# A change to a kernel

A Trainium2 kernel in raw Bass. Each change is traced through the code before it is run; then its result is given, and at the end why.

## The inputs

From the reference program:

~~~python
kernel_name = 'mk_adj_preln_d2_adj_r2_2c888b'
_drawn_inputs = setup_inputs
def setup_inputs(seed: int=0):
    np.random.seed(seed)
    _w = jnp.asarray
    def _rec_inputs():
        import jax
        import jax.numpy as jnp
        _gk = jax.random.key(seed)
        x = -0.001003 + 1 * jax.random.normal(jax.random.fold_in(_gk, 1), (6144, 128), jnp.float32)
        _a = jax.random.bernoulli(jax.random.fold_in(_gk, 2), 0.000325521, (6144, 6144))
        adj = _a.astype(jnp.int32)
        return (x, adj)
    x, adj = _rec_inputs()
    def _L0_gnn_setup():
        import jax, jax.numpy as jnp
        import numpy as np
        M = 6144
        N = 6144
        D = 128
        TEMPERATURE = 0.07
        NEG_PAD = jnp.float32(-2 ** 32 + 1)
        key = jax.random.key(seed)
        k1, k2, k3, k4 = jax.random.split(key, 4)
        xx_anchor = jax.random.normal(k1, (M, D), dtype=jnp.float32)
        inp = jax.random.normal(k2, (N, D), dtype=jnp.float32)
        adj = (jax.random.uniform(k3, (M, N)) < 0.002).astype(jnp.int32)
        limit = jnp.sqrt(6.0 / (D + D)).astype(jnp.float32)
        weight = jax.random.uniform(k4, (D, D), minval=-limit, maxval=limit, dtype=jnp.float32)
        return {'xx_anchor': xx_anchor, 'input': inp, 'adj': adj, 'weight': weight}
    _L0_gnn_all = _L0_gnn_setup()
    _L0_gnn_in = {k: v for k, v in _L0_gnn_all.items() if k in ('input', 'weight')}
    del _L0_gnn_all
    def _L1_gnn_setup():
        import jax, jax.numpy as jnp
        import numpy as np
        N = 4096
        IN = 128
        OUT = 128
        THR = 0.0001
        ALPHA = 0.2
        NEG = -1000000000.0
        key = jax.random.key(seed)
        k1, k2, k3, k4 = jax.random.split(key, 4)
        inp = jax.random.normal(k1, (N, IN), jnp.float32)
        W = jax.random.normal(k2, (IN, OUT), jnp.float32) * (1.414 * np.sqrt(2.0 / (IN + OUT)))
        a = jax.random.normal(k3, (2 * OUT, 1), jnp.float32) * (1.414 * np.sqrt(2.0 / (2 * OUT + 1)))
        adj = jax.random.randint(k4, (N, N), 0, 2, jnp.int32)
        return {'input': inp, 'W': W, 'a': a, 'adj': adj, 'M': N}
    _L1_gnn_all = _L1_gnn_setup()
    _L1_gnn_in = {k: v for k, v in _L1_gnn_all.items() if k in ('W', 'a')}
    del _L1_gnn_all
    return {'x': x, 'adj': adj, 'L0_gnn_input': _L0_gnn_in['input'], 'L0_gnn_weight': _L0_gnn_in['weight'], 'L1_gnn_W': _L1_gnn_in['W'], 'L1_gnn_a': _L1_gnn_in['a']}
def setup_inputs(seed=0):
    import zlib
    import numpy as np
    out = dict(_drawn_inputs(seed))
    spreads = {}
    factors = {}
    for name, (base, spread) in spreads.items():
        noise = np.random.default_rng([zlib.crc32(name.encode()), seed]).standard_normal(out[name].shape)
        drawn = base * np.exp(spread * noise) if base else spread * noise
        out[name] = jnp.asarray(drawn.astype(out[name].dtype))
    for name, factor in factors.items():
        out[name] = (out[name] * factor).astype(out[name].dtype)
    return out
~~~

## The kernel

This version passes the check below. Parts that the changes do not touch are left out, as marked.

~~~python
import concourse.bass as bass
from concourse import mybir
import itertools
from contextlib import ExitStack
F32 = mybir.dt.float32
BF16 = mybir.dt.bfloat16
I32 = mybir.dt.int32
U32 = mybir.dt.uint32
U8 = mybir.dt.uint8
F8 = mybir.dt.float8e4
ALU = mybir.AluOpType
ACT = mybir.ActivationFunctionType
AX = mybir.AxisListType.X
P = 128
EPS = 1e-5
TEMPERATURE = 0.07
# ... lines 17 to 44 left out
def dense_path(nc, x, adj, inp, w0, w1, a, out):
    N, D = x.shape
    T = N // P
    C = 512
    NC = N // C
    Q = C // P
# ... lines 51 to 54 left out
    with ExitStack() as ctx:
        def sb(name, shape, dt=F32):
            return ctx.enter_context(nc.sbuf_tensor("d_" + name, shape, dt))
        def sem(name):
            return ctx.enter_context(nc.semaphore("d_" + name))
        x_all = sb("x_all", [P, T, D])
# ... lines 61 to 71 left out
        ident = sb("ident", [P, P])
        zero_c = sb("zero_c", [P, 1])
# ... lines 74 to 79 left out
        hid = sb("hid", [P, D])
        hid_t = sb("hid_t", [P, P])
        proj_t = sb("proj_t", [P, P])
        src_all = sb("src_all", [P, T])
# ... lines 84 to 103 left out
        with nc.Block() as block:
            @block.sync
            def _(sp):
                sp.dma_start(x_all[:], x_v).then_inc(loaded, 16)
                sp.dma_start(values[:], inp_v).then_inc(loaded, 16)
                sp.dma_start(w_sb[:, 0, :], w0).then_inc(loaded, 16)
                sp.dma_start(w_sb[:, 1, :], w1).then_inc(loaded, 16)
                sp.dma_start(a_sb[:], a_v, allow_slow_non_contiguous=True).then_inc(loaded, 16)
                sp.wait_ge(loaded, 80)
            @block.gpsimd
            def _(pool):
                pool.memset(ident[:], 0.0).then_inc(ident_z, 1)
# ... lines 116 to 118 left out
                pool.affine_select(out=ident[:], in_=ident[:], compare_op=ALU.not_equal, fill=1.0, base=0,
                                   pattern=[[-1, P]], channel_multiplier=1).then_inc(ident_r, 1)
# ... lines 121 to 138 left out
        with nc.Block() as block:
            key_loaded, key_turned, key_kept = sem("key_loaded"), sem("key_turned"), sem("key_kept")
            @block.sync
            def _(sp):
                sp.sem_inc(key_turned, 1)
                with sp.Fori(0, T) as t:
                    sp.wait_ge(key_turned, t + 1)
                    sp.dma_start(key_in[:], inp_v[:, t, :]).then_inc(key_loaded, 16)
            @block.tensor
            def _(pe):
                pe.wait_ge(ident_r, 1)
                pe.sem_inc(key_kept, 1)
                with pe.Fori(0, T) as t:
                    pe.wait_ge(key_loaded, t * 16 + 16)
                    pe.wait_ge(key_kept, t + 1)
                    nc.tensor.transpose(tp_ps[0][:, 0:P], key_in[:], ident[:]).then_inc(key_turned, 1)
            @block.scalar
            def _(act):
                with act.Fori(0, T) as t:
                    act.wait_ge(key_turned, t + 2)
                    nc.scalar.copy(keys_t[:, bass.ds(t * P, P)], tp_ps[0][:, 0:P]).then_inc(key_kept, 1)
        def attention(layer):
# ... lines 161 to 169 left out
            z_r, e_r, row_done = lsem("z_r"), lsem("e_r"), lsem("row_done")
            with nc.Block() as block:
                @block.sync
                def _(sp):
                    sp.sem_inc(adj_used, 1)
                    with sp.Fori(0, T) as t:
                        sp.wait_ge(adj_used, t + 1)
                        sp.dma_start(adj_sb[:], adj[bass.ds(t * P, P), :]).then_inc(adj_loaded, 16)
# ... lines 178 to 187 left out
                def _(dve):
                    link = Chain(dve, chain)
                    with dve.Fori(0, T) as t:
# ... lines 191 to 222 left out
                        nc.vector.tensor_scalar(scores[:], scores[:], row_max[:], None,
                                                ALU.subtract).then_inc(centred, 1)
# ... lines 225 to 238 left out
                        else:
                            link(nc.vector.scalar_tensor_tensor(z[:], out_ps[:, 0:D], factor[:], values[:, t, :],
                                                                ALU.mult, ALU.add))
                            nc.vector.tensor_scalar(zneg[:], z[:], 0.0, None, ALU.min).then_inc(z_r, 1)
                            link(nc.vector.tensor_scalar(z[:], z[:], 0.0, -1.0, ALU.max, ALU.add))
                            dve.wait_ge(e_r, t + 1)
# ... lines 245 to 249 left out
                def _(act):
                    with act.Fori(0, T) as t:
                        if layer == 0:
                            act.wait_ge(hid_turned, t + 1)
                            nc.scalar.copy(hid_t[:], sm_ps[:, 0:P]).then_inc(hid_kept, 1)
                            act.wait_ge(proj_r, t + 1)
                            nc.scalar.copy(proj_t[:], sm_ps[:, P:2 * P]).then_inc(proj_kept, 1)
                        act.wait_ge(centred, t + 1)
                        nc.scalar.activation(scores[:], scores[:], ACT.Exp, bias=zero_c[:],
                                             scale=1.0 if layer else 1.0 / TEMPERATURE,
                                             accum_out=row_sum[:]).then_inc(exp_r, 1)
                        for c in range(NC):
                            act.wait_ge(turned, t * NC + (c + 1))
                            nc.scalar.copy(p_t[:, c % 2, :], tp_ps[c % 2][:]).then_inc(turned_kept, 1)
                        if layer:
                            act.wait_ge(z_r, t + 1)
                            nc.scalar.activation(zneg[:], zneg[:], ACT.Exp, bias=zero_c[:], scale=1.0).then_inc(e_r, 1)
                @block.tensor
                def _(pe):
# ... lines 269 to 275 left out
                    with pe.Fori(0, T) as t:
                        if layer == 0:
                            pe.wait_ge(hid_r, t + 1)
                            nc.tensor.transpose(sm_ps[:, 0:P], hid[:], ident[:]).then_inc(hid_turned, 1)
# ... lines 280 to 311 left out
        with nc.Block() as block:
            @block.vector
            def _(dve):
                link = Chain(dve, chain)
                with dve.Fori(0, T) as t:
                    layer_norm_relu(link, x_all[:, t, :]).then_inc(hid_r, 1)
# ... lines 318 to 323 left out
            def _(pe):
                pe.wait_ge(bcast_r, 1)
                pe.sem_inc(valid_kept, 1)
                with pe.Fori(0, T) as t:
                    pe.wait_ge(hid_r, t + 1)
                    nc.tensor.transpose(tp_ps[0][:, 0:P], hid[:], ident[:]).then_inc(hid_turned, 1)
# ... lines 330 to 340 left out
            def _(act):
                with act.Fori(0, T) as t:
                    act.wait_ge(hid_turned, t + 1)
                    nc.scalar.copy(hid_t[:], tp_ps[0][:, 0:P]).then_inc(hid_kept, 1)
                    act.wait_ge(both_r, t + 1)
                    nc.scalar.copy(values[:, t, :], tp_ps[1][:, 0:P]).then_inc(both_kept, 1)
                    nc.scalar.copy(proj_t[:], tp_ps[1][:, P:2 * P]).then_inc(both_kept, 1)
                    act.wait_ge(parts_r, t + 1)
                    nc.scalar.copy(keys_t[:, bass.ds(t * P, P)], sm_ps[:, 0:P]).then_inc(parts_kept, 1)
                    nc.scalar.copy(src_all[:, bass.ds(t, 1)], sm_ps[:, 2 * P:2 * P + 1]).then_inc(parts_kept, 1)
# ... lines 351 to 353 left out
        with nc.Block() as block:
            @block.sync
            def _(sp):
                sp.dma_start(out_v, x_all[:]).then_inc(stored, 16)
                sp.wait_ge(stored, 16)
def fast_path(nc, x, adj, inp, w0, w1, a, out, overflow):
    N, D = x.shape
    T = N // P
    B = 4
# ... lines 363 to 366 left out
    FOLD = 512
    BLOCKS = N // FOLD
    G = 3
# ... lines 370 to 375 left out
    SLOTS = 16
    BG = B * G
    LW = 2 * SLOTS + 1
    LP = LW + 1
    REC = D + 3
# ... lines 381 to 384 left out
    PIECES = 3
    RW = PIECES * SLOTS
    GAP = 512.0
    Q = 8
# ... lines 389 to 403 left out
    with ctx:
        def sb(name, shape, dt=F32):
            return ctx.enter_context(nc.sbuf_tensor(name, shape, dt))
# ... lines 407 to 410 left out
        x_all = sb("x_all", [P, T, D])
# ... lines 412 to 417 left out
        E = [E0[:]] + [arena[:, i * T * REC:(i + 1) * T * REC].rearrange("p (t c) -> p t c", c=REC) for i in range(2)]
# ... lines 419 to 424 left out
        src_all = sb("src_all", [P, T])
        pen_all = sb("pen_all", [P, T, SLOTS], BF16)
# ... lines 427 to 436 left out
        above = sb("above", [P, G, B, SLOTS])
# ... lines 438 to 442 left out
        over_end = sb("over_end", [P, BG])
        over = sb("over", [P, 4])
        over1 = sb("over1", [P, 1])
        below = sb("below", [P, BG, P], BF16)
        pick = sb("pick", [P, BG, 2, SLOTS])
        idx_f = sb("idx_f", [P, BG])
        spare_row = sb("spare_row", [P, B, G])
        no_edge = sb("no_edge", [P, BG])
        X = sb("X", [P, 2, BG, D])
        no_row = sb("no_row", [P, B, P])
        g_r = sb("g_r", [P, B, D])
        g3 = sb("g3", [P, PIECES, B, D], BF16)
        hx = sb("hx", [P, B, D])
        hx_t = sb("hx_t", [P, B, P])
        hid = sb("hid", [P, B, D])
        hid_t = sb("hid_t", [P, B, P])
        RTp = sb("RTp", [P, BG, P])
        s_e = sb("s_e", [P, 2, BG])
        s_w = sb("s_w", [P, BG])
        s3 = sb("s3", [P, BG, PIECES], BF16)
        pick3 = sb("pick3", [P, BG, PIECES, SLOTS], BF16)
        sc = sb("sc", [P, B, SLOTS])
        ex = sb("ex", [P, B, SLOTS])
        mi = sb("mi", [P, B, 2])
        mi_w = sb("mi_w", [P, B, 2])
        mi3 = sb("mi3", [P, B, PIECES, 2], BF16)
        mie = sb("mie", [P, BG, 2])
        d_e = sb("d_e", [P, BG])
        x_e = sb("x_e", [P, BG])
# ... lines 472 to 483 left out
        shift_x = sb("shift_x", [P, T])
        hs = sb("hs", [P, 2, B, REC])
        hs_b = hs[:].rearrange("p q b c -> p (q b c)").bitcast(BF16).rearrange("p (q b c) -> p q b c", q=2, b=B)
        cap = sb("cap", [P, B])
# ... lines 488 to 493 stand in the diff
        tri_le = sb("tri_le", [P, P], BF16)
        bits = sb("bits", [P, BLOCKS, P], BF16)
        key_one = sb("key_one", [P, P], BF16)
        key_add = sb("key_add", [P, FOLD], BF16)
        iota_b = sb("iota_b", [P, P], BF16)
        slot_of = sb("slot_of", [P, BG, SLOTS], BF16)
        half_c = sb("half_c", [P, 1])
        zero_c = sb("zero_c", [P, 1])
# ... lines 502 to 506 left out
        K = [bank("K0"), bank("K1")]
# ... lines 508 to 530 left out
        hid_r, hid_turned, hid_kept, h_r, h_kept, rec_r = (sem(s) for s in (
            "hid_r", "hid_turned", "hid_kept", "h_r", "h_kept", "rec_r"))
        table_stored = [sem("table_stored0"), sem("table_stored1")]
        hx_r, hx_turned, hx_kept, g_made, g_high, g3_r = (sem(s) for s in (
            "hx_r", "hx_turned", "hx_kept", "g_made", "g_high", "g3_r"))
# ... lines 536 to 544 stand in the diff
            return bass.ds(FROM[b] * G, SIZES[b] * G)
        def wait(eng, s, value):
            if value > 0:
                eng.wait_ge(s, value)
        def x_of(b):
# ... lines 550 to 552 left out
        p_e = SB[:, 288:288 + BG]
# ... lines 554 to 557 left out
        def cols(bank_, b):
            return bank_[:, 0:SIZES[b] * D].rearrange("p (b m) -> p b m", m=D)
        def quads(bank_):
            return bank_[:].rearrange("p (b m) -> p b m", b=B)
        X_flat = X[:].rearrange("p q e d -> p (q e d)")
# ... lines 563 to 570 stand in the diff
        cand_w = cand[:].rearrange("p b l e -> p (b l e)")
        above_w = above[:].rearrange("p g b s -> p (g b s)")
        sm = code_f[:, 112:112 + B]
        sc2, vm2, ex2 = (cand_w[:, i * Q * SLOTS:(i + 1) * Q * SLOTS].rearrange("p (t s) -> p t s", s=SLOTS)
                         for i in range(3))
        pk, pk_w = (above_w[:, i * Q * 3:(i + 1) * Q * 3].rearrange("p (t k) -> p t k", k=3) for i in range(2))
        pk3 = above_w[:, 48:48 + Q * PK // 2].bitcast(BF16).rearrange("p (t k) -> p t k", k=PK)
# ... lines 578 to 580 left out
        nval, sm2 = code_f[:, 80:80 + Q], code_f[:, 96:96 + Q]
        RPARTS = [sum((SIZES[k] * G + 3) // 4 for k in range(b)) for b in range(NB + 1)]
        def parts_of(b):
            return RPARTS[b + 1] - RPARTS[b]
        S2 = [W0, W1]
        S3 = [SA, SB]
        att2 = [K[0], K[1], G0, G1]
        def halves(j):
            return [b for b in range(NB) if FROM[b] // B == j]
        def rows4(j):
            return bass.ds(j * B, B)
        def rows8(i):
            return bass.ds(i * Q, Q)
        def edges8(i):
            return bass.ds(i * QG, QG)
        with nc.Block() as block:
            @block.sync
            def _(sp):
                def store(b):
                    sp.wait_ge(rec_r, b + 1)
                    sp.dma_start(table_of(b), hs[:, b % 2, 0:SIZES[b], :]).then_inc(table_stored[b % 2], 16)
                for n in range(NB):
                    for u in range(SIZES[n]):
                        for third in range(G):
                            load = (FROM[n] + u) * G + third
                            wait(sp, signed, load - RING + 1)
                            sp.dma_start(ring[:, load % RING, :],
                                         rows_of(adj, n)[:, u, third * THIRD:(third + 1) * THIRD]
                                         ).then_inc(adj_loaded[load % RING], 16)
                            if load == RING - 1:
                                sp.dma_start(w_sb[:, 0, :], w0).then_inc(w_loaded, 16)
                                sp.dma_start(w_sb[:, 1, :], w1).then_inc(w_loaded, 16)
                                sp.dma_start(a_sb[:, 0:2], a_v, allow_slow_non_contiguous=True).then_inc(w_loaded, 16)
                                full = (NB - 2) * B
                                sp.dma_start(x_all[:, 0:full, :].rearrange("p (b j) d -> p b j d", j=B),
                                             x[0:full * P, :].rearrange("(b p j) d -> p b j d", p=P, j=B)
                                             ).then_inc(x_loaded, 16)
                                for b in (NB - 2, NB - 1):
                                    sp.dma_start(x_all[:, tiles(b), :], rows_of(x, b)).then_inc(x_loaded, 16)
                            if load == 2 * RING - 1:
                                sp.dma_start(inp_sb, inp_v).then_inc(inp_loaded, 16)
# ... lines 622 to 625 left out
                for q in range(2):
                    sp.wait_ge(table_stored[q], 16 * len(range(q, NB, 2)))
                def own(j):
                    for b in halves(j):
                        at = FROM[b] - j * B
                        sp.dma_start(hs[:, j % 2, at:at + SIZES[b], :], table_of(b)).then_inc(h2_r[j % 2], 16)
                own(0)
# ... lines 633 to 639 stand in the diff
                        sp.dma_start(rows_of(out, b), x_all[:, tiles(b), :]).then_inc(out_stored, 16)
                sp.wait_ge(out_stored, 16 * NB)
            @block.gpsimd
            def _(pool):
# ... lines 644 to 648 left out
                for b in range(BLOCKS):
                    last = pool.affine_select(out=bits[:, b, :], in_=bits[:, b, :], compare_op=ALU.not_equal,
                                       fill=float(FOLD // 2 << b), base=0, pattern=[[-1, P]], channel_multiplier=1)
# ... lines 652 to 655 left out
                pool.iota(key_add[32:33, :], pattern=[[1, FOLD]], base=-(FOLD // 2), channel_multiplier=0,
                          allow_small_or_imprecise_dtypes=True).then_inc(key_const, 1)
                pool.wait_ge(key_const, 1)
                pool.memset(ident[:], 0.0)
                pool.memset(tri_lt[:], 1.0)
                pool.memset(tri_le[:], 1.0)
                pool.memset(ones[:], 1.0)
                pool.memset(a_sb[:, 2:3], 1.0)
# ... lines 664 to 671 stand in the diff
                pool.affine_select(out=step_of[:], in_=step_of[:], compare_op=ALU.not_equal, fill=-1.0, base=1,
                                   pattern=[[-1, P]], channel_multiplier=1)
                pool.affine_select(out=tri_lt[:], in_=tri_lt[:], compare_op=ALU.is_gt, fill=0.0, base=0,
                                   pattern=[[1, P]], channel_multiplier=-1)
                pool.affine_select(out=tri_le[:], in_=tri_le[:], compare_op=ALU.is_ge, fill=0.0, base=0,
                                   pattern=[[1, P]], channel_multiplier=-1)
                pool.iota(iota_b[:], pattern=[[1, P]], base=0, channel_multiplier=0,
                          allow_small_or_imprecise_dtypes=True)
                pool.iota(spare_row[:], pattern=[[1, B], [THIRD, G]], base=1, channel_multiplier=15,
                          allow_small_or_imprecise_dtypes=True)
                pool.iota(slot_of[:], pattern=[[0, BG], [-1, SLOTS]], base=0, channel_multiplier=1,
# ... lines 683 to 685 left out
                def neighbours(b, first, last):
                    pool.wait_ge(idx_r, b + 1)
                    if b < NB - 1:
                        wait(pool, att_r, b - 1)
# ... lines 690 to 695 left out
                def records(g, first, last):
                    for t in range(first, last):
                        pool.indirect_dma_start(
                            out=E[g][:, t, :], out_offset=None, in_=tables[g],
                            in_offset=bass.IndirectOffsetOnAxis(ap=idx_near[:, t, g:g + 1], axis=0)
                        ).then_inc(E_r[g][t // Q], 16)
# ... lines 702 to 705 left out
                for n in range(1, NB):
                    neighbours(n - 1, 0, BG)
# ... lines 708 to 719 left out
                neighbours(NB - 1, 0, BG)
                records(1, 12, 5 * Q)
# ... lines 722 to 727 left out
            def _(act):
                link = Chain(act, act_chain)
                act.wait_ge(key_const, 1)
                def convert(n, c):
                    load = FROM[n] * G + c
                    act.wait_ge(adj_loaded[load % RING], (load // RING + 1) * 16)
                    wait(act, folded, load - RING + 1)
                    nc.scalar.activation(sign[:, load % RING, :], ring[:, load % RING, :], ACT.Sign, bias=half_c[:],
                                         scale=1.0, saturate=False).then_inc(signed, 1)
                def hidden_x(b):
                    act.wait_ge(ln_x_r, (FROM[b] + SIZES[b] - 1) // PART + 1)
                    wait(act, hx_turned, b)
                    for t in range(SIZES[b]):
                        tile = FROM[b] + t
                        last = nc.scalar.activation(hx[:, t, :], x_all[:, tile, :], ACT.Relu,
                                                    bias=shift_x[:, tile:tile + 1], scale=rstd_x[:, tile:tile + 1])
                    last.then_inc(hx_r, 1)
                def keep_turned_x(b):
                    act.wait_ge(hx_turned, b + 1)
                    wait(act, g_made, b)
                    nc.scalar.copy(hx_t[:, 0:SIZES[b]], cols(W0, b)).then_inc(hx_kept, 1)
                def keep_high(b):
                    act.wait_ge(g_made, b + 1)
                    wait(act, spread_r, FROM[b])
                    nc.scalar.copy(g3[:, 0, 0:SIZES[b]], cols(W0, b)).then_inc(g_high, 1)
# ... lines 753 to 766 left out
                def keep_h(b):
                    act.wait_ge(h_r, b + 1)
                    wait(act, table_stored[b % 2], 16 * (b // 2))
                    nc.scalar.copy(hs[:, b % 2, 0:SIZES[b], 0:D], cols(W1, b)).then_inc(h_kept, 1)
                def exponent(b):
                    act.wait_ge(centred, b + 1)
                    nc.scalar.activation(ex[:, 0:SIZES[b]], sc[:, 0:SIZES[b]], ACT.Exp, bias=zero_c[:],
                                         scale=1.0 / TEMPERATURE).then_inc(ex_r, 1)
                def exponent_of_edges(b):
                    act.wait_ge(d_r, b + 1)
                    nc.scalar.activation(x_e[:, 0:SIZES[b] * G], d_e[:, 0:SIZES[b] * G], ACT.Exp, bias=zero_c[:],
                                         scale=1.0 / TEMPERATURE).then_inc(exp_e_r, 1)
                def hidden(b):
                    act.wait_ge(ln_r, b + 1)
                    wait(act, hid_turned, b)
                    for t in range(SIZES[b]):
                        last = nc.scalar.activation(hid[:, t, :], x_all[:, FROM[b] + t, :], ACT.Relu,
                                                    bias=shift[:, t:t + 1], scale=rstd[:, t:t + 1])
                    last.then_inc(hid_r, 1)
                def keep_turned(b):
                    act.wait_ge(hid_turned, b + 1)
                    wait(act, h_r, b)
                    nc.scalar.copy(hid_t[:, 0:SIZES[b]], cols(W1, b)).then_inc(hid_kept, 1)
                for n in range(NB + 5):
# ... lines 791 to 820 left out
                    if n == 0:
                        act.wait_ge(wt_r, 1)
                        nc.scalar.copy(w1_t[:], W0[:, 0:P]).then_inc(wt_kept, 1)
                        act.wait_ge(ws_r, 1)
                        nc.scalar.copy(w1_s[:], W0[:, P:P + 3]).then_inc(ws_kept, 1)
                    if n == 1:
# ... lines 827 to 834 stand in the diff
                    nc.scalar.activation(ex2, sc2, ACT.Exp, bias=zero_c[:], scale=1.0).then_inc(ex2_r, 1)
                def exponent2_of_edges(i):
                    act.wait_ge(d2_r, i + 1)
                    nc.scalar.activation(x2_e, u_e.rearrange("p t g -> p (t g)"), ACT.Exp, bias=zero_c[:],
                                         scale=1.0).then_inc(exp2_e_r, 1)
# ... lines 840 to 849 left out
            def _(dve):
# ... lines 851 to 856 left out
                tt, ts, stt = nc.vector.tensor_tensor, nc.vector.tensor_scalar, nc.vector.scalar_tensor_tensor
                copy = nc.vector.tensor_copy
# ... lines 859 to 866 left out
                def decode(b):
# ... lines 868 to 871 left out
                    copy(code_f[:, 0:w], kk)
# ... lines 873 to 875 left out
                    link(ts(col_f[:, 0:w], col_i[:, 0:w], float(1 - (BIAS_E + KEY_BITS) * FOLD), None, ALU.add))
                    for level in range(LEVELS):
                        ts(exp_i[:, 0:w], code_f[:, 0:w].bitcast(I32), 23, None, ALU.logical_shift_right)
                        link(ts(top_i[:, 0:w], code_f[:, 0:w].bitcast(I32), 0x7F800000, None, ALU.bitwise_and))
                        stt(cand[:, 0:size, level, :], exp_i[:, 0:w].rearrange("p (b e) -> p b e", b=size), float(FOLD),
                            col_f[:, 0:w].rearrange("p (b e) -> p b e", b=size), ALU.mult, ALU.add)
                        link(tt(code_f[:, 0:w], code_f[:, 0:w], top_i[:, 0:w].bitcast(F32), ALU.subtract))
# ... lines 883 to 910 left out
                def ends_of_rows(b):
# ... lines 912 to 914 left out
                    tt(below[:, 0:n_e], iota_b[:].unsqueeze(1).broadcast_to([P, n_e, P]),
                       SA[:, BG:BG + n_e].unsqueeze(2).broadcast_to([P, n_e, P]), ALU.is_lt).then_inc(below_r, 1)
                    tt(lists3[:, q, 0:size, :, 2 * SLOTS].rearrange("p b g -> p g b"),
                       SA[:, 0:n_e].rearrange("p (b g) -> p g b", g=G), cum[:, 1:G + 1, 0:size], ALU.subtract)
                    tt(over_end[:, 0:n_e], over_end[:, 0:n_e], SA[:, BG:BG + n_e], ALU.max).then_inc(lists3_r, 1)
                def columns_of_edges(b):
# ... lines 921 to 926 left out
                    tt(pick[:, 0:n_e], ohs_all[:, edges(b), :].unsqueeze(2).broadcast_to([P, n_e, 2, SLOTS]),
                       led[:, :, 0:2 * SLOTS].rearrange("p e (c s) -> p e c s", c=2), ALU.mult).then_inc(lists_kept, 1)
# ... lines 929 to 938 left out
                def record(b):
# ... lines 940 to 951 left out
                    tt(pieces[:, :, 2 * D + 2], dst_w[:, 0:size], pieces[:, :, 2 * D + 1], ALU.subtract).then_inc(rec_r, 1)
# ... lines 953 to 963 left out
                def pieces_of_scores(b):
                    n_e = SIZES[b] * G
                    s, parts = s_e[:, b % 2, 0:n_e], s3[:, 0:n_e]
# ... lines 967 to 971 left out
                    tt(pick3[:, 0:n_e], ohs_all[:, edges(b), :].unsqueeze(2).broadcast_to([P, n_e, PIECES, SLOTS]),
                       parts.unsqueeze(3).broadcast_to([P, n_e, PIECES, SLOTS]), ALU.mult).then_inc(so_r, 1)
                def split_g(b):
# ... lines 975 to 978 left out
                    tt(g3[:, 2, 0:size], g_r[:, 0:size], g3[:, 1, 0:size], ALU.subtract).then_inc(g3_r, 1)
                def centre(b):
# ... lines 981 to 986 left out
                    tt(score_, score_, mi[:, 0:size, 0:1].broadcast_to([P, size, SLOTS]), ALU.subtract).then_inc(centred, 1)
                def normalise(b):
                    size = SIZES[b]
                    parts = mi3[:, 0:size]
# ... lines 991 to 996 left out
                    tt(parts[:, :, 2, :], mi_w[:, 0:size], parts[:, :, 1, :], ALU.subtract).then_inc(p_r, 1)
                def differences(b):
# ... lines 999 to 1003 left out
                    tt(d_e[:, 0:n_e], s_e[:, b % 2, 0:n_e], mie[:, 0:n_e, 0], ALU.subtract).then_inc(d_r, 1)
                def shares(b):
# ... lines 1006 to 1008 left out
                    wait(dve, att_r, b)
# ... lines 1010 to 1017 left out
                def norms_of_x(k):
# ... lines 1019 to 1028 left out
                    stt(shift_x[:, part], mv_x[:, :, 0], -1.0, rstd_x[:, part], ALU.mult, ALU.mult).then_inc(ln_x_r, 1)
                def rows_without_edges(b):
                    wait(dve, att_r, b)
# ... lines 1032 to 1044 left out
                def norms(b):
                    ts(var[:], mv[:, :, 1], EPS, None, ALU.add)
                    link(ts(half_var[:], mv[:, :, 1], EPS, -0.5, ALU.add, ALU.mult))
                    wait(dve, hid_r, b)
                    rsqrt_of(rstd[:], var[:], half_var[:], newton[:])
                    stt(shift[:], mv[:, :, 0], -1.0, rstd[:], ALU.mult, ALU.mult).then_inc(ln_r, 1)
# ... lines 1051 to 1105 left out
                link(nc.vector.reduce_max(over[:, 3:4], over_end[:], AX))
                ts(over[:, 0:1], over[:, 0:1], float(FOLD), None, ALU.is_ge)
                ts(over[:, 1:2], over[:, 1:2], float(FOLD), None, ALU.is_ge)
                ts(over[:, 2:3], over[:, 2:3], 0.0, None, ALU.is_gt)
                link(ts(over[:, 3:4], over[:, 3:4], float(P), None, ALU.is_gt))
# ... lines 1111 to 1116 stand in the diff
                        pieces = E[g][:, rows8(i), D:D + 2].bitcast(BF16)[:, :, 0:PIECES]
                        last = tt(sel[i % 2][:, :, g], ohs_all[:, edges8(i), :].rearrange("p (t g) s -> p t g s", g=G)[:, :, g, :]
                                  .unsqueeze(2).broadcast_to([P, Q, PIECES, SLOTS]),
                                  pieces.unsqueeze(3).broadcast_to([P, Q, PIECES, SLOTS]), ALU.mult)
                    last.then_inc(take_r, 1)
                    dve.wait_ge(take_r, i + 1)
# ... lines 1123 to 1131 stand in the diff
                    tt(sc2, sc2, pk[:, :, 1:2].broadcast_to([P, Q, SLOTS]), ALU.subtract).then_inc(cen2, 1)
                    nc.vector.reduce_sum(nval, vm2, AX)
                def norm2(i):
                    dve.wait_ge(ex2_r, i + 1)
                    link(nc.vector.reduce_sum(sm2, ex2, AX))
                    link(nc.vector.reciprocal(pk[:, :, 2], sm2))
                    pieces = pk3[:, :, 0:3 * PIECES].rearrange("p t (c k) -> p t c k", k=3)
                    stt(pk3[:, :, PK - 1], pk[:, :, 2], THR, nval, ALU.is_gt, ALU.mult)
                    link(copy(pieces[:, :, 0, :], pk))
                    link(tt(pk_w, pk, pieces[:, :, 0, :], ALU.subtract))
                    link(copy(pieces[:, :, 1, :], pk_w))
                    tt(pieces[:, :, 2, :], pk_w, pieces[:, :, 1, :], ALU.subtract).then_inc(pk_r, 1)
                def spread_shares(i):
                    return S3[i % 2][:, 0:QG * PK].rearrange("p (e k) -> p e k", k=PK)
                def differences2(i):
                    dve.wait_ge(shares2_r, i + 1)
                    link(nc.vector.reduce_sum(
                        m3, spread_shares(i)[:, :, 0:3 * PIECES].rearrange("p e (c k) -> p e k c", k=3), AX))
                    m = m3.rearrange("p (t g) k -> p t g k", g=G)
                    for g in range(G):
                        last = tt(u_e[:, :, g], E[g][:, rows8(i), D + 2], m[:, :, g, 0], ALU.add)
                    link(last)
                    link(stt(u_e, u_e, ALPHA, u_e, ALU.mult, ALU.max))
                    link(tt(u_e, u_e, m[:, :, :, 1], ALU.subtract))
                    ts(u_e, u_e, 0.0, None, ALU.min).then_inc(d2_r, 1)
                def weights2(i):
                    dve.wait_ge(exp2_e_r, i + 1)
                    link(tt(w_e, x2_e, m3[:, :, 2], ALU.mult))
                    link(stt(w_e, w_e, THR, w_e, ALU.is_ge, ALU.mult))
                    link(tt(shares_of(i), w_e, spread_shares(i)[:, :, PK - 1], ALU.mult))
                def shares2(j):
                    wait(dve, att2_r, j - 1)
# ... lines 1164 to 1193 stand in the diff
                    if e1:
                        shares2(2 * (i - 1) + 1)
                    if e2:
                        result(2 * (i - 2) + 1)
# ... lines 1198 to 1200 left out
            def _(pe):
                mm, tr = nc.tensor.matmul, nc.tensor.transpose
                pe.wait_ge(key_const, 1)
                def fold(n, c):
                    tile, third = FROM[n] + c // G, c % G
                    load = tile * G + third
                    if third == 0:
                        wait(pe, keys_used, tile - 1)
                    pe.wait_ge(signed, load + 1)
                    bank_ = K[tile % 2]
                    if third == 0:
                        mm(bank_[:], key_one[:], key_add[:], start=True, stop=False)
                    for j in range(TB):
                        last = mm(bank_[:], bits[:, third * TB + j, :], sign[:, load % RING, j * FOLD:(j + 1) * FOLD],
                                  start=False, stop=(third == G - 1 and j == TB - 1))
                    last.then_inc(folded, 1)
                def spread(b, t):
# ... lines 1218 to 1220 left out
                    wait(pe, spread_used, FROM[b] + t // 3)
                    for g in range(G):
                        for c in range(PIECES):
                            last = mm(spread_bank(t)[:, g * P:(g + 1) * P], R_all[:, (FROM[b] + t) * G + g, :],
                                      g3[:, c, t, :], start=(c == 0), stop=(c == PIECES - 1))
                    last.then_inc(spread_r, 1)
                def first_edges(b):
                    pe.wait_ge(deg_r, b + 1)
                    wait(pe, lists_kept, b)
                    wait(pe, rec_r, b - 2)
                    n_e = SIZES[b] * G
                    rhs = deg[:, 0:SIZES[b]].rearrange("p b g -> p (b g)")
                    mm(SA[:, 0:n_e], tri_lt[:], rhs, start=True, stop=True)
                    mm(SA[:, BG:BG + n_e], tri_le[:], rhs, start=True, stop=True).then_inc(pref_r, 1)
                def make_R(b):
                    pe.wait_ge(below_r, b + 1)
                    wait(pe, spread_used, FROM[b])
                    for i in range(0, SIZES[b] * G, 4):
# ... lines 1239 to 1241 left out
                        mm(one_hot_bank(i // 4)[:, 0:width * P], step_of[:],
# ... lines 1243 to 1282 left out
                def attend(b):
                    pe.wait_ge(no_row_r, b + 1)
                    pe.wait_ge(RTp_r, b + 1)
                    if att_of(b) is W1:
                        wait(pe, h_kept, b)
# ... lines 1288 to 1294 left out
                def turn_hx(b):
                    pe.wait_ge(hx_r, b + 1)
                    wait(pe, g3_r, b)
                    wait(pe, spread_used, FROM[b])
# ... lines 1299 to 1306 left out
                def turn_hid(b):
                    pe.wait_ge(hid_r, b + 1)
                    wait(pe, h_kept, b)
# ... lines 1310 to 1312 left out
                def project_hid(b):
                    pe.wait_ge(hid_kept, b + 1)
                    pe.wait_ge(lists_kept, min(b + 3, NB))
                    wait(pe, rec_r, b)
# ... lines 1317 to 1320 left out
                for n in range(NB + 5):
# ... lines 1322 to 1361 left out
                    if n == 0:
                        pe.wait_ge(pool_const, 1)
                        pe.wait_ge(w_loaded, 48)
                        tr(W0[:, 0:P], w_sb[:, 1, :], ident[:]).then_inc(wt_r, 1)
                        pe.wait_ge(wt_kept, 1)
                        mm(W0[:, P:P + 3], w1_t[:], a_sb[:], start=True, stop=True).then_inc(ws_r, 1)
                        pe.wait_ge(ws_kept, 1)
                    if n == 1:
                        pe.wait_ge(inp_summed, 1)
                        mm(W1[:, 0:D], ones[:], inp_sum[:], start=True, stop=True).then_inc(mean_r, 1)
# ... lines 1372 to 1383 stand in the diff
                    for t in range(Q):
                        for g in range(G):
                            e = t * G + g
                            last = mm(S3[i % 2][:, e * PK:(e + 1) * PK], R_all[:, i * QG + e, :], pk3[:, t, :],
                                      start=True, stop=True)
# ... lines 1389 to 1399 stand in the diff
                        edge_shares2(i - 1)
                    if 0 <= i - 2:
                        attend2(2 * (i - 2) + 1)
                    if i < NQ:
# ... lines 1404 to 1428 left out
~~~

## The check

Each version is built for the chip and then run in the instruction-level simulator with its race detector on. The run must end, and the outputs must be finite and agree with the reference within bounds. A version can fail by a data race, a semaphore race, a deadlock, NaN or inf, wrong values, a read of memory that it has not written, or a refusal by the build. The simulator fills memory that was never written with NaN and refuses most reads of bytes that still belong to an earlier tile. The race detector takes semaphore waits and drains, with what follows from them, as order. Queue order serves between TensorE's matmuls and transposes, except in the row-tile case below; on another engine it does not order a compute instruction's write after an earlier compute instruction's read, whatever the distance. It also counts as data races, when nothing orders them, two engines on one PSUM bank and 32-partition quadrant, reads included; two matmuls from different row tiles of one tiling mode into one bank and quadrant; and two Pool instructions in which different Q7 cores both read or both write the same 16 partitions, the cores being counted from each operand's start partition. A wait on an engine's compute instruction covers its earlier compute instructions. Most reads of SBUF or PSUM bytes last written under another tensor's name are refused, padding included.

## Change 1, to the kernel above

~~~diff
--- before.py
+++ after.py
@@ -488,6 +488,9 @@
         dst_w = sb("dst_w", [P, B])
         ident = sb("ident", [P, P])
         step_of = sb("step_of", [P, P], BF16)
+        ident_b = sb("ident_b", [P, P], BF16)
+        src3 = sb("src3", [P, T, PIECES], BF16)
+        src_w = sb("src_w", [P, T])
         ones = sb("ones", [P, P])
         inp_sum = sb("inp_sum", [P, D])
         tri_lt = sb("tri_lt", [P, P], BF16)
@@ -536,9 +539,9 @@
         over_r, over_sum = sem("over_r"), sem("over_sum")
         E_r = [[sem(f"E{g}_r{i}") for i in range(NQ)] for g in range(G)]
         h2_r = [sem("h2_r0"), sem("h2_r1")]
-        take_r, rows2_r, cen2, ex2_r, pk_r, shares2_r, d2_r, exp2_e_r, RTp2_r, att2_r, z_r, e_r, out_r, out_stored = (
+        take_r, rows2_r, cen2, ex2_r, pk_r, shares2_r, d2_r, exp2_e_r, RTp2_r, att2_r, src_r, neg_r, e_r, out_r, out_stored = (
             sem(s) for s in ("take_r", "rows2_r", "cen2", "ex2_r", "pk_r", "shares2_r", "d2_r", "exp2_e_r", "RTp2_r",
-                             "att2_r", "z_r", "e_r", "out_r", "out_stored"))
+                             "att2_r", "src_r", "neg_r", "e_r", "out_r", "out_stored"))
         def tiles(b):
             return bass.ds(FROM[b], SIZES[b])
         def edges(b):
@@ -563,8 +566,7 @@
         def late(start):
             return X_flat[:, start:start + B * D].rearrange("p (b d) -> p b d", d=D)
         RTp2 = [RTp[:], X_flat[:, 0:BG * P].rearrange("p (e r) -> p e r", r=P)]
-        z = [late(BG * P), late(BG * P + B * D)]
-        zr = [late(BG * P + 2 * B * D), hid[:]]
+        zr = [late(BG * P), hid[:]]
         h2 = [hs[:, q, :, 0:D] for q in range(2)]
         sel = [b[:, 0:QG * RW].rearrange("p (t g c s) -> p t g c s", t=Q, g=G, c=PIECES) for b in (
             g3[:].rearrange("p c b d -> p (c b d)"), below[:].rearrange("p e r -> p (e r)"))]
@@ -633,7 +635,7 @@
                 own(1)
                 for j in range(T // B):
                     if j + 2 < T // B:
-                        sp.wait_ge(z_r, j + 1)
+                        sp.wait_ge(att2_r, j + 1)
                         own(j + 2)
                     sp.wait_ge(out_r, j + 1)
                     for b in halves(j):
@@ -664,8 +666,11 @@
                 pool.memset(cum[:, G, :], 0.0)
                 pool.memset(hs[:], 0.0)
                 pool.memset(step_of[:], 0.0)
+                pool.memset(ident_b[:], 0.0)
                 link(pool.memset(zero_c[:], 0.0))
                 pool.affine_select(out=ident[:], in_=ident[:], compare_op=ALU.not_equal, fill=1.0, base=0,
+                                   pattern=[[-1, P]], channel_multiplier=1)
+                pool.affine_select(out=ident_b[:], in_=ident_b[:], compare_op=ALU.not_equal, fill=1.0, base=0,
                                    pattern=[[-1, P]], channel_multiplier=1)
                 link(pool.affine_select(out=step_of[:], in_=step_of[:], compare_op=ALU.not_equal, fill=1.0, base=0,
                                         pattern=[[-1, P]], channel_multiplier=1))
@@ -827,8 +832,9 @@
                         act.wait_ge(mean_r, 1)
                         nc.scalar.mul(mean_b[:], W1[:, 0:D], 1.0 / N).then_inc(mean_kept, 1)
                 def elu_parts(j):
-                    act.wait_ge(z_r, j + 1)
-                    link(nc.scalar.activation(zr[j % 2], z[j % 2], ACT.Relu, bias=zero_c[:], scale=-1.0))
+                    act.wait_ge(att2_r, j + 1)
+                    nc.scalar.activation(zr[j % 2], quads(att2[j % 4]), ACT.Relu, bias=zero_c[:], scale=-1.0).then_inc(neg_r, 1)
+                    act.wait_ge(neg_r, j + 1)
                     nc.scalar.activation(zr[j % 2], zr[j % 2], ACT.Exp, bias=zero_c[:], scale=-1.0).then_inc(e_r, 1)
                 def exponent2(i):
                     act.wait_ge(cen2, i + 1)
@@ -1111,6 +1117,11 @@
                 nc.vector.reduce_sum(over1[:], over[:], AX).then_inc(over_r, 1)
                 dve.wait_ge(over_sum, 1)
                 copy(overflow[0:1, 0:1], SB[0:1, 511:512])
+                def pieces_of_own():
+                    link(copy(src3[:, :, 0], src_all[:]))
+                    link(tt(src_w[:], src_all[:], src3[:, :, 0], ALU.subtract))
+                    link(copy(src3[:, :, 1], src_w[:]))
+                    tt(src3[:, :, 2], src_w[:], src3[:, :, 1], ALU.subtract).then_inc(src_r, 1)
                 def take(i):
                     for g in range(G):
                         dve.wait_ge(E_r[g][i], Q * 16)
@@ -1123,9 +1134,7 @@
                 def centre2(i):
                     dve.wait_ge(rows2_r, i + 1)
                     link(nc.vector.reduce_sum(sc2, S2[i % 2][:, 0:Q * RW].rearrange("p (t c s) -> p t s c", t=Q, c=PIECES), AX))
-                    link(tt(sc2, sc2, src_all[:, rows8(i)].unsqueeze(2).broadcast_to([P, Q, SLOTS]), ALU.add))
                     link(stt(sc2, sc2, ALPHA, sc2, ALU.mult, ALU.max))
-                    link(tt(sc2, sc2, pen_all[:, rows8(i), :], ALU.add))
                     copy(pk[:, :, 0], src_all[:, rows8(i)])
                     ts(vm2, sc2, -0.1 * FAR, None, ALU.is_gt)
                     link(nc.vector.reduce_max(pk[:, :, 1], sc2, AX))
@@ -1164,30 +1173,24 @@
                     e = bass.ds(j * BG, BG)
                     w = shares_of(j // 2)[:, (j % 2) * BG:(j % 2 + 1) * BG]
                     tt(RTp2[j % 2], RT_all[:, e, :], w.unsqueeze(2).broadcast_to([P, BG, P]), ALU.mult).then_inc(RTp2_r, 1)
-                def add_own(j):
-                    dve.wait_ge(att2_r, j + 1)
-                    dve.wait_ge(h2_r[j % 2], 16 * sum(len(halves(k)) for k in range(j % 2, j + 1, 2)))
-                    tt(z[j % 2], quads(att2[j % 4]), h2[j % 2], ALU.add).then_inc(z_r, 1)
                 def result(j):
-                    dve.wait_ge(z_r, j + 1)
-                    link(stt(x_all[:, rows4(j), :], z[j % 2], 0.0, x_all[:, rows4(j), :], ALU.max, ALU.add))
+                    dve.wait_ge(neg_r, j + 1)
+                    link(stt(x_all[:, rows4(j), :], quads(att2[j % 4]), 0.0, x_all[:, rows4(j), :], ALU.max, ALU.add))
                     dve.wait_ge(e_r, j + 1)
                     stt(x_all[:, rows4(j), :], zr[j % 2], -1.0, x_all[:, rows4(j), :], ALU.add, ALU.add).then_inc(out_r, 1)
+                pieces_of_own()
                 for i in range(NQ + 2):
                     e1, e2 = 0 <= i - 1 < NQ, 0 <= i - 2
                     if i < NQ:
                         take(i)
                     if e1:
                         differences2(i - 1)
-                    if e2:
-                        add_own(2 * (i - 2))
                     if i < NQ:
                         centre2(i)
                     if e1:
                         weights2(i - 1)
                         shares2(2 * (i - 1))
                     if e2:
-                        add_own(2 * (i - 2) + 1)
                         result(2 * (i - 2))
                     if i < NQ:
                         norm2(i)
@@ -1372,12 +1375,18 @@
                 pe.wait_ge(over_r, 1)
                 mm(SB[0:1, 511:512], over1[:], ones[:, 0:1], start=True, stop=True).then_inc(over_sum, 1)
                 def rows2(i):
+                    pe.wait_ge(src_r, 1)
+                    wait(pe, cen2, i - 1)
+                    parts = S2[i % 2][:, 0:Q * RW].rearrange("p (t c s) -> p t c s", t=Q, c=PIECES)
+                    mm(parts, ident_b[:], src3[:, rows8(i), :].unsqueeze(3).broadcast_to([P, Q, PIECES, SLOTS]),
+                       start=True, stop=False)
+                    mm(parts[:, :, 0, :], ident_b[:], pen_all[:, rows8(i), :], start=False, stop=False)
                     pe.wait_ge(take_r, i + 1)
-                    wait(pe, cen2, i - 1)
                     for t in range(Q):
                         for g in range(G):
                             last = mm(S2[i % 2][:, t * RW:(t + 1) * RW], RT_all[:, (i * Q + t) * G + g, :],
-                                      sel[i % 2][:, t, g].rearrange("p c s -> p (c s)"), start=(g == 0), stop=(g == G - 1))
+                                      sel[i % 2][:, t, g].rearrange("p c s -> p (c s)"), start=False,
+                                      stop=(t == Q - 1 and g == G - 1))
                     last.then_inc(rows2_r, 1)
                 def edge_shares2(i):
                     pe.wait_ge(pk_r, i + 1)
@@ -1389,11 +1398,13 @@
                     last.then_inc(shares2_r, 1)
                 def attend2(j):
                     pe.wait_ge(RTp2_r, j + 1)
-                    wait(pe, z_r, j - 3)
+                    wait(pe, out_r, j - 3)
+                    pe.wait_ge(h2_r[j % 2], 16 * sum(len(halves(k)) for k in range(j % 2, j + 1, 2)))
                     for t in range(B):
+                        mm(att2[j % 4][:, t * D:(t + 1) * D], ident[:], h2[j % 2][:, t, :], start=True, stop=False)
                         for g in range(G):
                             last = mm(att2[j % 4][:, t * D:(t + 1) * D], RTp2[j % 2][:, t * G + g, :],
-                                      E[g][:, j * B + t, 0:D], start=(g == 0), stop=(g == G - 1))
+                                      E[g][:, j * B + t, 0:D], start=False, stop=(g == G - 1))
                     last.then_inc(att2_r, 1)
                 for i in range(NQ + 2):
                     if 0 <= i - 1 < NQ:
~~~

### Trace

1. The diff, hunk by hunk.
- Allocations: new SBUF tensors `ident_b` (bf16), `src3` (bf16, [P, T, 3]) and `src_w`.
- Semaphores: `z_r` goes; `src_r` and `neg_r` come.
- Views: `z` goes; `zr[0]` moves to `late(BG * P)`, where `z[0]` was.
- SP: `own(j + 2)` waits on `att2_r` in place of `z_r`.
- Pool: a memset and an `affine_select` build `ident_b`.
- ScalarE `elu_parts`: Relu reads the bank `att2[j % 4]`, increments `neg_r`; a self-wait replaces `link`.
- VectorE: new `pieces_of_own` writes `src3`, `src_w`.
- `centre2`: the adds of `src_all` and `pen_all` go.
- `add_own` goes; `result` waits on `neg_r` and reads `att2[j % 4]`.
- TensorE `rows2`: two identity matmuls open `S2[i % 2]`; the rest run with `start=False`.
- `attend2`: waits on `out_r` and `h2_r`; an fp32 identity matmul of `h2` opens each column block.

2. Numbers. T = 6144/128 = 48, Q = 8, so NQ = 6 and j runs 0..11. BG = 12, RW = 48, `Q * RW` = 384 fp32, inside one 512-column bank.

3. Space. Growth per partition: `ident_b` 256 B, `src3` 48·3·2 = 288 B, `src_w` 192 B, 736 B in all. The total cannot be formed from the printed allocations.

4. `ident_b` on Pool. The memset stands before `link(pool.memset(zero_c[:], 0.0))`, and a wait on that instruction covers the earlier memsets, so the select reads zeros. The select is followed by `link(pool.affine_select(out=step_of...))`, which covers it in turn. Its neighbours are the `ident` select and the first `step_of` select, each on a different tensor. TensorE waits `pool_const` at n == 0; the increment line is left out, but it follows the linked select in Pool's code order if it closes the constants, as `tr(..., ident[:])` needs.

5. `src3` and `src_w`. Each is written whole under its own name: pieces 0 and 1 by linked steps and piece 2 by the last op, `src_w` before its first read. The last op increments `src_r`, and `rows2` opens with `pe.wait_ge(src_r, 1)`. Is `src_all` complete when `pieces_of_own` reads all 48 columns? Its writer is left out. VectorE has by then waited on itself through `link(nc.vector.reduce_max(over[:, 3:4], ...))` and on `over_sum`, which covers its own earlier writes. `src_r` also carries earlier VectorE writes of `pen_all` to TensorE; that writer is left out too.

6. Accumulation in `rows2`. The Trainium skill, "PSUM — Partial Sum Buffer", says a first matmul clears the written-bits of the whole bank and sets them on the columns it writes. The opening matmul writes columns 0..383 with `start=True`. The penalty matmul adds onto columns t·48 + 0..15, and the 24 edge matmuls add onto their 48 columns. One group, one clear. The operands of the two new matmuls are bf16 with bf16; the broadcast is a free-dimension step of 0 on the moving operand, and whether the builder takes it the Trainium skill does not say.

7. Does the earlier first write to `S2[i % 2]` race? It used to follow `take_r`; it now follows `src_r` and `cen2`. i = 0, 1: no `cen2` wait, and `src_r` is incremented after all VectorE work of the first phase. ScalarE's last reads of W0 and W1 (`keep_high`, `keep_h`) feed VectorE steps whose waits are left out. i = 2: `cen2 >= 1` covers the `reduce_sum` of `centre2(0)` on W0. i = 5: `cen2 >= 4` covers `centre2(3)` on W1. That closes the reuse.

8. The value of a penalised slot. Before: leaky(s + src) + pen. After: leaky(s + src + pen), so an empty slot holds about ALPHA·pen. The mask is `ts(vm2, sc2, -0.1 * FAR, None, ALU.is_gt)`. With pen = -FAR and ALPHA = 0.2 as in the reference, the slot holds -0.2·FAR, still below -0.1·FAR, so `vm2` is unchanged and the exponential still vanishes. A row with every slot empty has `nval` = 0, which zeroes its shares. FAR, ALPHA and the penalty value are left out. A valid slot gets s + src from three bf16 pieces, near fp32 accuracy.

9. Neighbours in `centre2`. `link(stt(sc2...))` still precedes `ts(vm2, ...)` and `reduce_max`. The two removed lines held links only, no cross-engine wait.

10. Accumulation in `attend2`. For t = 0: `start=True` writes columns 0..127, three adds follow. t = 1 clears the bank's bits and not its data; block 0 is complete by then, since matmuls finish in program order by the Trainium skill, "TensorE: Matmul & The Clock Gate". `ident` and `hs` are fp32, a matched pair. The result is att + h2, the old `z`.

11. Bank `att2[j % 4]`, three engines. TensorE writes, increments `att2_r`. ScalarE reads after `att2_r >= j + 1`, increments `neg_r`. VectorE reads after `neg_r >= j + 1`, so the two readers never overlap. The next ScalarE op, Exp, touches SBUF only. Reuse: j = 4 waits `out_r >= 1`, raised by the second `stt` of `result(0)`, which covers its bank read and follows `neg_r`. j = 11 waits `out_r >= 8`, for j = 7. Both readers precede the rewrite.

12. `h2` slots. The `h2_r` wait moved unchanged to TensorE. `own(j + 2)` overwrites `hs[:, j % 2]` after `att2_r >= j + 1`, raised by the last matmul of `attend2(j)`, which covers the identity matmuls. Can `own(j + 2)` increments meet the wait for j? They issue only after `attend2(j)` ends, so no.

13. `zr` reuse. Before, `z_r` came from VectorE and carried VectorE order. Now Relu(j) writes `zr[j % 2]` after `att2_r >= j + 1` only; `result(j - 2)` reads it last. `attend2(j)` waits `RTp2_r >= j + 1`. j = 2: `shares2(2)` runs at i = 2, after `weights2(1)` and before `result(0)`, whose call is `result(2 * (i - 2))` in the same trip. So `RTp2_r >= 3` does not cover `result(0)`.

14. The other waits for j = 2. `wait(pe, out_r, -1)` is skipped; `h2_r[0]` follows `att2_r >= 1` only. TensorE order: `edge_shares2(i - 1)` = `edge_shares2(2)`, the first call of trip i = 3, waits `pk_r >= 3`. `norm2(2)` raises that after `result(0)`. The lines fixing the place of `attend2(j)` for even j are left out; for odd j, `attend2(2 * (i - 2) + 1)` is printed after `edge_shares2(i - 1)`. j = 3, i = 3: `pk_r >= 3` from `norm2(2)` covers `result(0)` but precedes `result(1)`. `RTp2_r >= 4` comes from `shares2(3)`, also before `result(1)`. `out_r >= 0` is skipped.

15. So for j = 3, `rows2(3)` waits for a later VectorE signal, but it is called after `attend2(3)`. ScalarE's own order is left out: `exponent2_of_edges(2)` waits `d2_r >= 3` from VectorE trip 3, which follows `result(1)`. `elu_parts(3)` belongs to that trip's end, since `result(3)` closes trip 3; placed as `add_own(3)` was, it follows `exponent2_of_edges(2)` and `exponent2(3)`. For j = 2, `exponent2_of_edges(2)` again precedes the old `add_own(2)` position, and covers `result(0)`. The last trip, i = 7, has no such calls: j = 11 needs `result(9)` (end of trip 6). `attend2(11)` waits `RTp2_r >= 12` from `shares2(11)`, issued just before `result(9)`, and `out_r >= 8`, for j = 7. ScalarE's last VectorE wait is `d2_r >= 6`, early in trip 6, before `result(8)` and `result(9)`. Relu(11) writes `hid` with no printed wait covering `result(9)`'s read; Relu(10) against `result(8)` on `zr[0]` lacks one as well, as `RTp2_r >= 11` precedes `result(8)`.

16. Deadlock: every new wait is met by an earlier trip; for odd j, `out_r >= j - 3` comes two trips before.

17. Weighing. Values and banks close. The removed `z_r` was the order between `result(j - 2)` reading `zr` and the Relu rewriting it; in the tail, j = 10 and 11, no printed wait replaces it. Lines 840 to 849 are left out and unchanged. The forecast is a data race on `zr`.

Verdict before the run: it fails with a data race (chance of passing: 14 in 100).

### Result

The version failed with a data race.

~~~text
RaceCondition: Single-core race (core 0)
WRITE(X) without proper synchronization with prior op READ(X) which is DVE instruction #1954, but this WRITE is only synchronized with DVE instructions through #1952.
Prior Instruction I-5569 : DVE TensorScalarPtr wait:S[e_r]>=9 out=[dt.float32@x_all_set+4096:[[6144, 128], [1, 512]]] in=[dt.float32@X_set+1536:[[3072, 128], [1, 512]], -1, dt.float32@x_all_set+4096:[[6144, 128], [1, 512]]] op0=AluOpType.add reverse0=False op1=AluOpType.add reverse1=False apply_transpose=False is_tensor_scalar_addr=False is_scalar_tensor_tensor=True is_tensor_tensor_scan=False negate_second_output=False  update:S[out_r]++1
Current Instruction I-2376 : ACT Activation wait:S[att2_r]>=11 out=[dt.float32@X_set+1536:[[3072, 128], [1, 512]]] in=[dt.float32@G0_set:[[512, 128], [1, 512]], dt.float32@zero_c_set:[[1, 128], [1, 1]], -1, 0] func=ActivationFunctionType.Relu  update:S[neg_r]++1
~~~

## Trying a fix

Step 15 found this: `e_r` >= 9 marks DVE's `result(8)` reading `zr[0]`, at `X_set+1536`; `att2_r` >= 11 marks ACT's Relu(10) overwriting it. Relu(j) needs `out_r` >= j - 1, here 9. Waiting in `elu_parts` serves `hid` for odd j too.

~~~diff
--- before.py
+++ after.py
@@ -834,4 +834,5 @@
                 def elu_parts(j):
                     act.wait_ge(att2_r, j + 1)
+                    wait(act, out_r, j - 1)
                     nc.scalar.activation(zr[j % 2], quads(att2[j % 4]), ACT.Relu, bias=zero_c[:], scale=-1.0).then_inc(neg_r, 1)
                     act.wait_ge(neg_r, j + 1)
~~~

The second `stt` of `result(j - 2)` raises `out_r` to j - 1 after its read of `zr[j % 2]`, so the rewrite now follows it for both parities. That result stands one VectorE trip earlier and needs no later `elu_parts`, so a deadlock is unlikely, though ScalarE's call order is left out. No space is added. The remaining risk is a hidden fault in the penalty values or in the unprinted ordering of `pen_all`. Chance of passing: 85 in 100.

The patched version passed the check.

The run confirms that the added `out_r` wait closes the race and ends without deadlock in the simulator; the patched version was not run on a chip. The patch cures the fault: the awaited increment is made by the reading instruction itself. It gives up the overlap of Relu(10) with `result(8)` and of Relu(11) with `result(9)`, and no part of the change. The wait for odd j, on `hid`, was not tested alone.

## Why change 1 failed

The rule comes from the check. Another engine may rewrite a buffer only when the write is ordered after the buffer's last read, by a wait that covers that read directly or through other waits or drains. In the passing kernel `elu_parts(j)` waited on `z_r`, which VectorE raised in `add_own(j)`, after `result(j - 2)`. The signal in its place comes from TensorE, and that engine's own waits do not carry the read in the last trips.

The Trainium skill, "Trainium Architecture — The Big Picture", says engines synchronize only through semaphores. On a chip the Relu still waits for `att2_r`, but nothing holds it back until `result(8)` has read `zr[0]`, so `result(8)` could add values of j = 10 (not run).

The trace in hindsight. Step 15 decided it. It put j = 11 first; the run met j = 10 first, and the patched version covers both.

The first half of step 16 is false: `neg_r >= j + 1` in `result(j)` is met by Relu(j) of the same trip, and `att2_r >= j + 1` in `elu_parts(j)`, for odd j, by `attend2(j)` of the same trip. Neither closes a cycle, since the chain runs from `attend2(j)` to Relu(j) to `result(j)`. Its second half holds for odd j: `out_r >= j - 3` is raised by `result(j - 4)`, so `attend2(5)` at i = 4 needs `result(1)`, which closes i = 2, two trips before.

Steps 4, 5, 7, 8, 14 and 15 rested on left-out lines; step 15 guessed ScalarE's call order. The patched version settles space, the broadcast operand and the penalised slot in the simulator, and the report at j = 10 fits earlier trips being ordered.

To carry over. When a wait moves from one engine's semaphore to another's, list every access that the old semaphore ordered, the last reads of reused buffers among them, and check that each is still ordered. Run the last trips by hand, where conditional calls drop out and take their waits with them.
